# A change to a kernel

A Trainium2 kernel in raw Bass. Each change is traced through the code before it is run; then its result is given, and at the end why.

## The inputs

From the reference program:

~~~python
kernel_name = 'mk_prb_d1_jaxref_r8_cb12b9'
~~~

The reference program's inputs, by name, type and shape:

~~~text
L0_attn_x: float32 [2, 1024, 128]
L0_attn_wq: float32 [128, 1024]
L0_attn_wk_down: float32 [128, 64]
L0_attn_wv_down: float32 [128, 64]
L0_attn_wk_up: float32 [32, 128]
L0_attn_wv_up: float32 [32, 128]
L0_attn_wo: float32 [1024, 128]
L0_ffn_Wqkv: float32 [6, 128, 3072]
L0_ffn_q_scale: float32 [6, 64]
L0_ffn_k_scale: float32 [6, 64]
L0_ffn_Wo: float32 [6, 1024, 128]
L0_ffn_ln_g: float32 [6, 128]
L0_ffn_ln_b: float32 [6, 128]
L0_ffn_W1: float32 [6, 128, 682]
L0_ffn_b1: float32 [6, 682]
L0_ffn_W2: float32 [6, 341, 128]
L0_ffn_b2: float32 [6, 128]
~~~

## The kernel

This version passes the check below. Parts that the changes do not touch are left out, as marked.

~~~python
from contextlib import ExitStack
import numpy as np
import concourse.bass as bass
from concourse import mybir
F32 = mybir.dt.float32
ALU = mybir.AluOpType
ACT = mybir.ActivationFunctionType
AXX = mybir.AxisListType.X
P = 128
B, T, D = 2, 1024, 128
NT = T // P
TILES = B * NT
GH, KV, GD, LAT = 8, 2, 128, 32
REP = GH // KV
G_SCALE = float(GD) ** -0.5
DEPTH, LH, LD, WIN = 6, 16, 64, 32
HALF = LD // 2
NG = LH // 4
NP = LH // 2
NW = P // WIN
QK_SCALE = 8.0
FF = int(D * 4 * 2 / 3)
FJ = [(0, 128), (128, 128), (256, FF - 256)]
CH = 512
NC = B * T // CH
CR = 8
NEG = -1.0e30
C_ID, C_MEAN, C_CAUS, C_SEL, C_ONE, C_CAP, C_HALF = 0, 128, 256, 384, 896, 928, 928 + 64 * NT
C_N = C_HALF + 1
(V_QA, V_QB, V_KA, V_KB, V_NKA, V_NKB, V_G, V_B, V_B1A, V_B1G, V_B2) = 0, 1, 2, 3, 4, 5, 6, 7, 8, 11, 14
V_N = 15
def shape_constants():
    c = np.zeros((P, C_N), np.float32)
    i = np.arange(P)
    c[:, C_ID:C_ID + P] = np.eye(P)
    c[:, C_MEAN:C_MEAN + P] = 1.0 / D
    c[:, C_CAUS:C_CAUS + P] = np.where(i[None, :] <= i[:, None], 3.0e38, NEG)
    for g in range(NG):
        s = np.zeros((P, P), np.float32)
        s[32 * g + i // 32, i] = 1.0
        c[:, C_SEL + P * g:C_SEL + P * (g + 1)] = s
    c[i, C_ONE + i // 32] = 1.0
    r, k = i[:, None] % WIN, np.arange(2 * WIN)[None, :]
    inside = (k >= r) & (k <= r + WIN)
    for n in range(NT):
        ok = inside & ((i[:, None] >= WIN) | (k >= WIN)) if n == 0 else inside
        c[:, C_CAP + 64 * n:C_CAP + 64 * (n + 1)] = np.where(ok, 3.0e38, NEG)
    c[:, C_HALF] = -0.5
    f = np.float32
    half = np.arange(0, LD, 2, dtype=f)
    inv_freq = f(1.0) / np.power(f(10000.0), half / f(LD))
    t = np.arange(T, dtype=f)
    freqs = t[:, None] * inv_freq[None, :]
    base = (half + f(0.4 * LD)) / f(1.4 * LD)
    power = (t - f(T // 2)) / f(WIN // 2)
    scale = np.power(base[None, :], power[:, None])
    cos, sin = np.cos(freqs), np.sin(freqs)
    tabs = [cos * scale, sin * scale, cos / scale, sin / scale]
    tabs = np.stack([np.tile(x.T, (4, 1)) for x in tabs]).astype(f)
    return c, np.ascontiguousarray(tabs)
def build(nc, x, wq, wkd, wvd, wku, wvuT, wo, wqkv, lwo, w1, w2, par, cst_d, tab_d, out):
    ctx = ExitStack()
    with ctx:
        def sb(name, shape):
            return ctx.enter_context(nc.sbuf_tensor(name, shape, F32))
        def sem(name):
            return ctx.enter_context(nc.semaphore(name))
        cst = sb("cst", [P, C_N])
# ... lines 69 to 72 left out
        W2 = sb("W2", [P, 3, D])
        tabs = sb("tabs", [P, 2, 2, 2, T])
        ident = cst[:, C_ID:C_ID + P]
        meanw = cst[:, C_MEAN:C_MEAN + P]
        caus = cst[:, C_CAUS:C_CAUS + P]
        ones4 = cst[:, C_ONE:C_ONE + 32]
        def sel(g):
            return cst[:, C_SEL + P * g:C_SEL + P * (g + 1)]
        X = sb("X", [P, B, T + 1])
        X1 = sb("X1", [P, B, T + 1])
        res = sb("res", [P, TILES, D])
# ... lines 84 to 92 left out
        sq = sb("sq", [P, 2, CH])
        swp = sb("swp", [P, 2, CH])
        ssc = sb("ssc", [P, 2 * P])
        inv = sb("inv", [P, 2 * P])
        rq8 = sb("rq8", [P, 2, LH])
        prob = sb("prob", [P, 2, LH * 64])
        nmax = sb("nmax", [P, LH])
# ... lines 100 to 103 left out
        fs = sb("fs", [P, CH])
        xc = sb("xc", [P, CH])
        fsq = sb("fsq", [P, CH])
        rstd = sb("rstd", [P, CH])
        xn = sb("xn", [P, CH])
        gl = [ptile[:, 0:4, :].rearrange("p a b -> p (a b)"),
              ptile[:, 4:8, :].rearrange("p a b -> p (a b)"),
# ... lines 111 to 130 left out
        banks = ctx.enter_context(nc.psum_tensor("banks", [P, 8 * 512], F32))
        def bk(i):
            return banks[:, 512 * i:512 * i + 512]
        def two(i):
            return banks[:, 512 * i:512 * i + 1024]
        scores_ps = two(3).rearrange("p (h k) -> p h k", h=LH)
        outputs_ps = two(5).rearrange("p (h d) -> p h d", h=LH)
        counted = {
            "pe": ("ln_xT wvo_mm lq_mm lk_mm lkk_mm lvl_mm ls_mm lt_mm ly_mm lo_mm v_mm u_mm ss_mm rqT_mm "
                   "rkb_mm s_mm pt_mm pv_mm ot_mm wo_mm f_mu f_var f_a f_g f_out_mm fin_mm").split(),
            "act": ("xs_cp x_init wvo_cp lx_cp lq_cp lkl_cp lvl_cp ls_exp lt_cp ly_cp v_cp u_sq s_exp pt_cp ot_cp "
                   "f_sq f_gl").split(),
            "dve": ("lo_add st_bn st_ag st_eps ln_x ls_cap ls_max ls_neg ls_rec ls_nrm u_c u_s ss_cl rqT_cp k_nrm s_rq "
                   "s_cap s_max s_sub s_sum s_inv o_nrm wo_add tab_sc f_cp f_xc f_eps f_xn f_aff f_h x_new "
                   "fin_add").split(),
            "pool": ("st_pow zeroed u_rot ss_inv f_pow").split(),
        }
        s = {n: sem(n) for v in counted.values() for n in v}
        def credit(eng, name):
            for n in counted[name]:
                eng.sem_inc(s[n], CR)
        c_in, w_in, ffw_in, qkvw_in, tab_in = (sem(n) for n in ("c_in", "w_in", "ffw_in", "qkvw_in", "tab_in"))
# ... lines 153 to 155 left out
        def slots(eng, layer, slot):
            slot(layer, 0, 0, True, False, False)
            slot(layer, 0, 1, True, True, False)
            with eng.Fori(1, TILES // 2) as k:
                slot(layer, k, 0, True, True, True)
                slot(layer, k, 1, True, True, True)
            slot(layer, TILES // 2, 0, False, True, True)
            slot(layer, TILES // 2, 1, False, False, True)
        def column(n):
            return n * P + n // NT
# ... lines 166 to 168 left out
        def groups(i):
            return (i + 4) // 4
        def done_groups(j):
            return sum(groups(bodies[k][0]) for k in range(j))
        NTR = done_groups(len(bodies))
        @block.sync
        def _(sp):
            for q in kd_in + vd_in:
                sp.sem_inc(q, CR)
            sp.dma_start(cst[:, :], cst_d).then_inc(c_in, 16)
            sp.dma_start(res[:, :, :], x.rearrange("b (t p) d -> p (b t) d", p=P)).then_inc(xl_in, 16)
            sp.dma_start(gwo, wo.rearrange("(h p) n -> p h n", p=P)).then_inc(lat_w, 16)
            sp.dma_start(gwku, wku).then_inc(lat_w, 16)
            sp.dma_start(gwvu, wvuT).then_inc(lat_w, 16)
            with sp.Fori(0, B * KV) as it:
                kv = sp.snap(it % KV)
                sp.wait_ge(s["lvl_mm"], CR + it)
                sp.dma_start(gwq, wq[bass.ds(kv, 1), :, :].rearrange("a p n -> p (a n)")).then_inc(lat_wq, 16)
                sp.dma_start(gwk, wkd[bass.ds(kv, 1), :, :].rearrange("a p n -> p (a n)")).then_inc(lat_wq, 16)
                sp.dma_start(gwv, wvd[bass.ds(kv, 1), :, :].rearrange("a p n -> p (a n)")).then_inc(lat_wq, 16)
            def load_attention(layer):
                sp.dma_start(Wqkv[:, :], wqkv[bass.ds(layer, 1), :, :].rearrange("a p n -> p (a n)")).then_inc(qkvw_in, 16)
                sp.dma_start(Wo[:, :, :], lwo[bass.ds(layer, 1), :, :].rearrange("a (k p) n -> p (a k) n", p=P)).then_inc(qkvw_in, 16)
                for kind in range(2):
                    for fn in range(2):
                        for hf in range(2):
                            sp.dma_start(tabs[:, kind, fn, hf, :], tab_d[2 * kind + fn, :, :]).then_inc(tab_in, 16)
            sp.wait_ge(s["zeroed"], CR + 7)
            load_attention(0)
            with sp.Fori(0, DEPTH) as layer:
                sp.wait_ge(s["x_new"], CR + layer * NC + NC)
                sp.dma_start(parv[:, :], par[bass.ds(layer, 1), :, :].rearrange("a p n -> p (a n)")).then_inc(w_in, 16)
                sp.dma_start(W1[:, :], w1[bass.ds(layer, 1), :, :].rearrange("a p n -> p (a n)")).then_inc(ffw_in, 16)
                sp.dma_start(W2[:, :, :], w2[bass.ds(layer, 1), :, :, :].rearrange("a p k n -> p (a k) n")).then_inc(ffw_in, 16)
                def slot(layer, k, par_, a, b, c):
                    n = k * 2 + par_
                    G, GK = layer * TILES + n, layer * (TILES // 2) + k
                    if a:
                        sp.wait_ge(s["pv_mm"], CR + G - 1)
                        sp.wait_ge(s["v_cp"], CR + G * 2 + 2)
                        for o in range(2):
                            r = 64 * o
                            src = vs[:, par_, 512 * o:512 * (o + 1)]
                            prev = vs[:, 1 - par_, 512 * o:512 * (o + 1)]
                            for w in range(NW):
                                sp.dma_start(vd[par_][r + 32:r + 64, w, o, :], src[32 * w:32 * w + 32, :]).then_inc(vd_in[par_], 16)
                                before = src[32 * w - 32:32 * w, :] if w else prev[96:128, :]
                                sp.dma_start(vd[par_][r:r + 32, w, o, :], before).then_inc(vd_in[par_], 16)
                        sp.wait_ge(s["k_nrm"], CR + G * 2 + 2)
                        for h in range(4):
                            sp.dma_start(kd[par_][32 * h:32 * h + 32, :, h, :], kr[32 * h:32 * h + 32, :, :]).then_inc(kd_in[par_], 16)
                slots(sp, layer, slot)
                following = sp.snap((layer + 1) % DEPTH)
                sp.wait_ge(s["wo_mm"], CR + layer * TILES + TILES)
                sp.wait_ge(s["u_s"], CR + (layer + 1) * TILES * 4)
                load_attention(following)
            sp.wait_ge(qkvw_in, 32 * (DEPTH + 1))
            sp.wait_ge(tab_in, 128 * (DEPTH + 1))
            for g4 in range(TILES // 4):
                sp.wait_ge(s["fin_add"], CR + g4 + 1)
                sp.dma_start(out.rearrange("b (t p) d -> p (b t) d", p=P)[:, 4 * g4:4 * g4 + 4, :],
                             res[:, 4 * g4:4 * g4 + 4, :]).then_inc(out_in, 16)
            sp.wait_ge(out_in, 16 * (TILES // 4))
        @block.gpsimd
        def _(pool):
            credit(pool, "pool")
            pool.memset(X[:, :, 0:1], 0.0).then_inc(s["zeroed"], 1)
            pool.memset(X1[:, :, 0:1], 0.0).then_inc(s["zeroed"], 1)
            pool.memset(vs[:, 1, :], 0.0).then_inc(s["zeroed"], 1)
            pool.wait_ge(c_in, 16)
            pool.wait_ge(s["st_eps"], CR + 1)
            pool.tensor_tensor(rstd[:, 0:TILES], rstd[:, 32:32 + TILES],
                               cst[:, C_HALF:C_HALF + 1].to_broadcast([P, TILES]), ALU.pow).then_inc(s["st_pow"], 1)
            pool.wait_ge(s["lo_add"], CR + B * KV * NT)
            pool.wait_ge(lat_wq, 16 * 3 * B * KV)
            pool.wait_ge(s["lq_mm"], CR + B * KV * 8)
            for i in range(4):
                pool.memset(arena[:, 4096 * i:4096 * (i + 1)], 0.0).then_inc(s["zeroed"], 1)
            with pool.Fori(0, DEPTH) as layer:
                def slot(layer, k, par_, a, b, c):
                    n = k * 2 + par_
                    G, GK = layer * TILES + n, layer * (TILES // 2) + k
                    if not a:
                        return
                    for u in range(4):
                        pool.wait_ge(s["u_s"], CR + G * 4 + u + 1)
                        if u < 2:
                            dst = qr[:, par_, 4 * u:4 * u + 4, :]
                        else:
                            dst = kr[:, 4 * (u - 2):4 * (u - 2) + 4, :]
                        pool.tensor_tensor(dst, dst, swp[:, u % 2, :].rearrange("p (j t) -> p j t", j=4),
                                           ALU.add).then_inc(s["u_rot"], 1)
                    pool.wait_ge(s["ss_cl"], CR + G + 1)
                    pool.tensor_tensor(inv[:, :], ssc[:, :], cst[:, C_HALF:C_HALF + 1].to_broadcast([P, 2 * P]),
                                       ALU.pow).then_inc(s["ss_inv"], 1)
                slots(pool, layer, slot)
                for c in range(NC):
                    F = layer * NC + c
                    pool.wait_ge(s["f_eps"], CR + F + 1)
                    pool.tensor_tensor(rstd[:, :], rstd[:, :], cst[:, C_HALF:C_HALF + 1].to_broadcast([P, CH]),
                                       ALU.pow).then_inc(s["f_pow"], 1)
        @block.scalar
        def _(act):
            credit(act, "act")
            for g4 in range(TILES // 4):
                act.wait_ge(s["ln_xT"], CR + g4 + 1)
                b, t0 = divmod(4 * g4, NT)
                ins = act.activation(X[:, b, 1 + P * t0:1 + P * (t0 + 4)], bk(g4 % 2), ACT.Copy)
# ... lines 277 to 279 left out
            with act.Fori(0, B * KV) as it:
# ... lines 281 to 295 left out
                def exps(j):
                    J = it * len(bodies) + j
                    n = (bodies[j][0] + 1) * P
                    act.wait_ge(s["ls_neg"], CR + J + 1)
                    act.wait_ge(s["lt_mm"], CR + it * NTR + (done_groups(j - 1) if j >= 2 else 0))
                    act.activation(gp[:, j % 2, 0:n], two(2 * (j % 2))[:, 0:n], ACT.Exp, bias=gst[:, 8 + j % 2:9 + j % 2],
                                   scale=G_SCALE, accum_out=gst[:, 12 + j % 2:13 + j % 2]).then_inc(s["ls_exp"], 1)
                def evacuate(j):
                    i, h = bodies[j]
                    if h == 0:
                        act.wait_ge(s["ly_mm"], CR + it * NT + i)
                    for g in range(groups(i)):
                        k = done_groups(j) + g
                        act.wait_ge(s["lt_mm"], CR + it * NTR + k + 1)
                        nb = min(4, i + 1 - 4 * g)
                        act.activation(gpt[:, h, 4 * g:4 * g + nb, :],
                                       bk(4 + k % 2)[:, 0:P * nb].rearrange("p (k t) -> p k t", k=nb), ACT.Copy)\
                           .then_inc(s["lt_cp"], 1)
                    if h == REP - 1:
                        act.wait_ge(s["ly_mm"], CR + it * NT + i + 1)
                        act.wait_ge(s["lo_mm"], CR + it * NT + i)
                        act.activation(gy, bk(6)[:, 256:256 + P], ACT.Copy).then_inc(s["ly_cp"], 1)
                exps(0)
                for j in range(len(bodies)):
                    if j + 1 < len(bodies):
                        exps(j + 1)
                    evacuate(j)
            def shift(layer, n, par_):
                act.wait_ge(s["x_new"], CR + layer * NC + n // 4 + 1)
                act.wait_ge(s["u_mm"], CR + (layer * TILES + n) * 4 - 4)
                act.activation(xs[0:64, par_, :], Xf[0:64, bass.ds(column(n) + 1, P)], ACT.Copy).then_inc(s["xs_cp"], 1)
                act.activation(xs[64:128, par_, :], Xf[64:128, bass.ds(column(n), P)], ACT.Copy).then_inc(s["xs_cp"], 1)
            with act.Fori(0, DEPTH) as layer:
                def slot(layer, k, par_, a, b, c):
                    n = k * 2 + par_
                    G, GK = layer * TILES + n, layer * (TILES // 2) + k
# ... lines 332 to 347 left out
                    if b:
                        act.wait_ge(s["s_sub"], CR + G)
                        act.activation(prob[:, 1 - par_, :], prob[:, 1 - par_, :], ACT.Exp).then_inc(s["s_exp"], 1)
                    if c:
                        for i in range(2):
                            act.wait_ge(s["ot_mm"], CR + (G - 2) * 2 + i + 1)
                            act.activation(otile[:, 4 * i:4 * i + 4, :], bk(7 - 2 * i).rearrange("p (k t) -> p k t", k=4),
                                           ACT.Copy).then_inc(s["ot_cp"], 1)
                def square(G, u):
                    act.wait_ge(s["u_mm"], CR + G * 4 + u + 1)
                    act.wait_ge(s["ss_mm"], CR + G * 4 + u - 1)
                    act.activation(sq[:, u % 2, :], bk(u % 2), ACT.Square).then_inc(s["u_sq"], 1)
                slots(act, layer, slot)
                def ln_square(c):
                    F = layer * NC + c
                    act.wait_ge(s["f_xc"], CR + F + 1)
                    act.wait_ge(s["f_var"], CR + F)
                    act.activation(fsq[:, :], xc[:, :], ACT.Square).then_inc(s["f_sq"], 1)
                ln_square(0)
                for c in range(NC):
                    F = layer * NC + c
                    if c + 1 < NC:
                        ln_square(c + 1)
                    for j, (_, m) in enumerate(FJ):
                        act.wait_ge(s["f_g"], CR + F * 3 + j + 1)
                        act.wait_ge(s["f_h"], CR + F * 3 + j - 2)
                        act.activation(gl[j][0:m, :], bk(3 + j % 2)[0:m, :], ACT.Gelu,
                                       bias=parv[0:m, V_B1G + j:V_B1G + j + 1]).then_inc(s["f_gl"], 1)
        @block.vector
        def _(dve):
            credit(dve, "dve")
            dve.wait_ge(xl_in, 16)
            st6 = fsq[:, 0:6 * TILES].rearrange("p (t k) -> p t k", k=6)
            ag = fs[:, 0:2 * TILES].rearrange("p (t k) -> p t k", k=2)
            for t in range(TILES):
                dve.bn_stats(st6[:, t, :], res[:, t, :]).then_inc(s["st_bn"], 1)
            for t in range(TILES):
                dve.wait_ge(s["st_bn"], CR + t + 1)
                dve.bn_aggr(ag[:, t, :], st6[:, t, :]).then_inc(s["st_ag"], 1)
            dve.wait_ge(s["st_ag"], CR + TILES)
            dve.tensor_scalar(rstd[:, 32:32 + TILES], ag[:, :, 1], 1e-5, None, ALU.add).then_inc(s["st_eps"], 1)
            dve.wait_ge(s["st_pow"], CR + 1)
            xln = prob[:, :, :].rearrange("p a (t d) -> p (a t) d", d=D)
            for t in range(TILES):
                dve.tensor_scalar(xln[:, t, :], res[:, t, :], ag[:, t, 0:1], rstd[:, t:t + 1], ALU.subtract, ALU.mult)\
                   .then_inc(s["ln_x"], 1)
            dve.wait_ge(s["x_init"], CR + TILES // 4)
            dve.sem_inc(s["x_new"], NC)
            def add_out(it, i):
                tile = (it // KV) * NT + i
                r = res[:, bass.ds(tile, 1), :].rearrange("p a d -> p (a d)")
                dve.wait_ge(s["lo_mm"], CR + it * NT + i + 1)
                dve.tensor_tensor(r, bk(7)[:, 0:D], r, ALU.add).then_inc(s["lo_add"], 1)
            with dve.Fori(0, B * KV) as it:
                def peak(j):
                    i, h = bodies[j]
                    J = it * len(bodies) + j
                    n = (i + 1) * P
                    S = two(2 * (j % 2))
                    dve.wait_ge(s["ls_mm"], CR + J + 1)
                    dve.tensor_tensor(S[:, i * P:n], S[:, i * P:n], caus, ALU.min).then_inc(s["ls_cap"], 1)
                    dve.wait_ge(s["ls_cap"], CR + J + 1)
                    dve.reduce_max(gst[:, 4 + j % 2:5 + j % 2], S[:, 0:n], AXX).then_inc(s["ls_max"], 1)
                    dve.wait_ge(s["ls_max"], CR + J + 1)
                    dve.tensor_scalar(gst[:, 8 + j % 2:9 + j % 2], gst[:, 4 + j % 2:5 + j % 2], -G_SCALE, None, ALU.mult)\
                       .then_inc(s["ls_neg"], 1)
                def normalise(j):
                    J = it * len(bodies) + j
                    n = (bodies[j][0] + 1) * P
                    dve.wait_ge(s["ls_exp"], CR + J + 1)
                    dve.reciprocal(gst[:, 16 + j % 2:17 + j % 2], gst[:, 12 + j % 2:13 + j % 2]).then_inc(s["ls_rec"], 1)
                    dve.wait_ge(s["ls_rec"], CR + J + 1)
                    dve.tensor_scalar(gp[:, j % 2, 0:n], gp[:, j % 2, 0:n], gst[:, 16 + j % 2:17 + j % 2], None, ALU.mult)\
                       .then_inc(s["ls_nrm"], 1)
# ... lines 422 to 430 left out
            with dve.Fori(0, DEPTH) as layer:
                dve.wait_ge(w_in, layer * 16 + 16)
                dve.wait_ge(tab_in, layer * 128 + 128)
                dve.tensor_scalar(parv[:, V_NKA:V_NKA + 1], parv[:, V_QB:V_QB + 1], -1.0, None, ALU.mult).then_inc(s["tab_sc"], 1)
                dve.tensor_scalar(parv[:, V_NKB:V_NKB + 1], parv[:, V_KB:V_KB + 1], -1.0, None, ALU.mult).then_inc(s["tab_sc"], 1)
# ... lines 436 to 463 left out
                def slot(layer, k, par_, a, b, c):
                    n = k * 2 + par_
                    G, GK = layer * TILES + n, layer * (TILES // 2) + k
# ... lines 467 to 481 left out
                    if b:
                        cap = cst[:, bass.ds(((n - 1) % NT) * 64 + C_CAP, 64)]
                        dve.wait_ge(s["s_rq"], CR + G)
                        dve.tensor_tensor(sm3, sm3, cap.rearrange("p (o k) -> p o k", o=1).to_broadcast([P, LH, 64]),
                                          ALU.min).then_inc(s["s_cap"], 1)
                        dve.wait_ge(s["s_cap"], CR + G)
                        dve.reduce_max(nmax[:, :], sm3, AXX).then_inc(s["s_max"], 1)
                        dve.wait_ge(s["s_max"], CR + G)
                        dve.tensor_tensor(sm3, sm3, nmax[:, :].rearrange("p (h o) -> p h o", o=1).to_broadcast([P, LH, 64]),
                                          ALU.subtract).then_inc(s["s_sub"], 1)
                    if a:
                        dve.wait_ge(s["ss_mm"], CR + G * 4 + 4)
                        dve.tensor_scalar(ssc[:, :], bk(2)[:, 0:2 * P], 1e-24, None, ALU.max).then_inc(s["ss_cl"], 1)
                    if c:
                        dve.wait_ge(s["pv_mm"], CR + G - 1)
                        dve.wait_ge(s["s_inv"], CR + G - 1)
                        dve.tensor_tensor(osb[:, :, :], outputs_ps,
                                          den[:, par_, :].rearrange("p (h o) -> p h o", o=1).to_broadcast([P, LH, LD]),
                                          ALU.mult).then_inc(s["o_nrm"], 1)
                    if a:
                        dve.wait_ge(s["rqT_mm"], CR + G + 1)
                        dve.tensor_scalar(rq8[:, par_, :].rearrange("p (g h) -> p g h", g=NG),
                                          bk(2)[:, 0:P].rearrange("p (g h) -> p g h", g=NG)[:, :, 0:4], QK_SCALE, None,
                                          ALU.mult).then_inc(s["rqT_cp"], 1)
                    if b:
                        dve.wait_ge(s["s_exp"], CR + G)
                        dve.reduce_sum(den[:, 1 - par_, :], sm3, AXX).then_inc(s["s_sum"], 1)
                        dve.wait_ge(s["s_sum"], CR + G)
                        dve.reciprocal(den[:, 1 - par_, :], den[:, 1 - par_, :]).then_inc(s["s_inv"], 1)
                    if a:
                        dve.wait_ge(s["rkb_mm"], CR + G + 1)
# ... lines 513 to 524 left out
                def shifted(c):
                    F = layer * NC + c
                    b, t0 = divmod(c * CH, T)
                    dve.wait_ge(s["wo_add"], CR + layer * TILES + TILES)
                    dve.tensor_copy(fs[0:64, :], X1[0:64, b, 1 + t0:1 + t0 + CH]).then_inc(s["f_cp"], 1)
                    dve.tensor_copy(fs[64:128, :], X1[64:128, b, t0:t0 + CH]).then_inc(s["f_cp"], 1)
                    dve.wait_ge(s["f_mu"], CR + F + 1)
                    dve.wait_ge(s["f_cp"], CR + F * 2 + 2)
                    dve.tensor_tensor(xc[:, :], bk(2), fs[:, :], ALU.subtract).then_inc(s["f_xc"], 1)
                def variance(c):
                    F = layer * NC + c
                    dve.wait_ge(s["f_var"], CR + F + 1)
                    dve.tensor_scalar(rstd[:, :], bk(2), 1e-5, None, ALU.add).then_inc(s["f_eps"], 1)
                def affine(c):
                    F = layer * NC + c
                    dve.wait_ge(s["f_pow"], CR + F + 1)
                    dve.scalar_tensor_tensor(xn[:, :], xc[:, :], -1.0, rstd[:, :], ALU.mult, ALU.mult).then_inc(s["f_xn"], 1)
                    dve.wait_ge(s["f_xn"], CR + F + 1)
                    dve.tensor_scalar(xn[:, :], xn[:, :], parv[:, V_G:V_G + 1], parv[:, V_B:V_B + 1], ALU.mult, ALU.add)\
                       .then_inc(s["f_aff"], 1)
                def gated(c, j):
                    F = layer * NC + c
                    m = FJ[j][1]
                    dve.wait_ge(s["f_a"], CR + F * 3 + j + 1)
                    dve.wait_ge(s["f_gl"], CR + F * 3 + j + 1)
                    dve.wait_ge(s["f_out_mm"], CR + F)
                    dve.scalar_tensor_tensor(hb[j][0:m, :], bk(j % 2)[0:m, :], parv[0:m, V_B1A + j:V_B1A + j + 1],
                                             gl[j][0:m, :], ALU.add, ALU.mult).then_inc(s["f_h"], 1)
# ... lines 553 to 555 left out
                for c in range(NC):
                    F = layer * NC + c
# ... lines 558 to 577 left out
        def _(pe):
            credit(pe, "pe")
            def mm(o, l, r, start=True, stop=True):
                return pe.matmul(o, l, r, start=start, stop=stop)
# ... lines 582 to 619 left out
                def scores(j):
                    i, h = bodies[j]
                    n = (i + 1) * P
                    if j >= 2:
                        pe.wait_ge(s["ls_exp"], CR + it * len(bodies) + j - 1)
                    for k in range(0, n, 512):
                        w = min(512, n - k)
                        ins = mm(two(2 * (j % 2))[:, k:k + w], gq[:, h, P * i:P * i + P], gk[:, k:k + w])
                    ins.then_inc(s["ls_mm"], 1)
# ... lines 629 to 640 left out
                        pe.wait_ge(s["lt_cp"], CR + it * NTR + done_groups(j + 1))
# ... lines 642 to 648 left out
                def project(i):
                    pe.wait_ge(s["ly_cp"], CR + it * NT + i + 1)
                    pe.wait_ge(s["lo_add"], CR + it * NT + i)
                    mm(bk(7)[:, 0:D], gy, gvo[:, bass.ds(it % KV, 1), :].rearrange("p a n -> p (a n)")).then_inc(s["lo_mm"], 1)
# ... lines 653 to 663 left out
            with pe.Fori(0, DEPTH) as layer:
                def unit(G, par_, u):
                    if u < 2:
                        pe.wait_ge(s["v_cp"], CR + G * 2 + 1 + u)
                    else:
                        pe.wait_ge(s["u_s"], CR + G * 4 + u - 1)
                    for j in range(4):
                        w = Wqkv[:, (4 * u + j) * P:(4 * u + j + 1) * P]
                        ins = mm(bk(u % 2)[:, P * j:P * j + P], w, xs[:, par_, :])
                    ins.then_inc(s["u_mm"], 1)
                def square_sums(G, u):
                    if u == 0:
                        pe.wait_ge(s["k_nrm"], CR + G * 2)
                    pe.wait_ge(s["u_sq"], CR + G * 4 + u + 1)
                    for gg in range(2):
                        g = 2 * (u % 2) + gg
                        for a_ in range(2):
                            ins = mm(bk(2)[32 * g:32 * g + 32, P * (u // 2):P * (u // 2) + P], ones4,
                                     sq[:, u % 2, P * (2 * gg + a_):P * (2 * gg + a_ + 1)], a_ == 0, a_ == 1)
                    ins.then_inc(s["ss_mm"], 1)
                def slot(layer, k, par_, a, b, c):
                    n = k * 2 + par_
                    G, GK = layer * TILES + n, layer * (TILES // 2) + k
# ... lines 687 to 741 left out
                    if c:
                        pe.wait_ge(s["o_nrm"], CR + G - 1)
                        for i in range(2):
                            for k in range(4):
                                pr = 4 * i + k
                                ins = pe.transpose(bk(7 - 2 * i)[:, P * k:P * k + P],
                                                   osb[:, 2 * pr:2 * pr + 2, :].rearrange("p a d -> p (a d)"), ident)
                            ins.then_inc(s["ot_mm"], 1)
                    if a:
                        pe.wait_ge(s["ss_inv"], CR + G + 1)
                        pe.transpose(bk(2)[:, 0:P], inv[:, 0:P], ident).then_inc(s["rqT_mm"], 1)
                    if c:
                        pe.wait_ge(s["ot_cp"], CR + (G - 1) * 2)
                        for k in range(NP):
                            ins = mm(bk(6)[:, 0:P], Wo[:, k, :], otile[:, k, :], k == 0, k == NP - 1)
                        ins.then_inc(s["wo_mm"], 1)
                    if a:
                        pe.wait_ge(s["rqT_cp"], CR + G + 1)
                        for g in range(NG):
                            ins = mm(bk(2)[:, P * g:P * g + P], sel(g), inv[:, P:2 * P])
                        ins.then_inc(s["rkb_mm"], 1)
                pe.wait_ge(qkvw_in, layer * 32 + 32)
                slots(pe, layer, slot)
                def mean(c):
                    F = layer * NC + c
                    pe.wait_ge(s["f_cp"], CR + F * 2 + 2)
                    if c == 0:
                        pe.wait_ge(s["k_nrm"], CR + (layer + 1) * TILES * 2)
                        pe.wait_ge(ffw_in, layer * 32 + 32)
                    else:
                        pe.wait_ge(s["f_eps"], CR + F)
                    mm(bk(2), meanw, fs[:, :]).then_inc(s["f_mu"], 1)
                def var(c):
                    F = layer * NC + c
                    pe.wait_ge(s["f_sq"], CR + F + 1)
                    mm(bk(2), meanw, fsq[:, :]).then_inc(s["f_var"], 1)
                def up(c, j):
                    F = layer * NC + c
                    j0, m = FJ[j]
                    pe.wait_ge(s["f_aff"], CR + F + 1)
                    if c == 0 and j < 2:
                        pe.wait_ge(s["u_s"], CR + (layer + 1) * TILES * 4)
                        pe.wait_ge(s["s_rq"], CR + (layer + 1) * TILES)
                    pe.wait_ge(s["f_h"], CR + F * 3 + (j - 1 if j == 2 else 0))
                    mm(bk(3 + j % 2)[0:m, :], W1[:, FF + j0:FF + j0 + m], xn[:, :]).then_inc(s["f_g"], 1)
                    mm(bk(j % 2)[0:m, :], W1[:, j0:j0 + m], xn[:, :]).then_inc(s["f_a"], 1)
                mean(0)
                var(0)
                for c in range(NC):
                    F = layer * NC + c
                    more = c + 1 < NC
                    if more:
# ... lines 794 to 796 left out
                    if more:
                        var(c + 1)
                    up(c, 2)
                    if c == 0:
                        pe.wait_ge(s["wo_add"], CR + (layer + 1) * TILES)
                        pe.wait_ge(s["ot_cp"], CR + (layer + 1) * TILES * 2)
                    if c >= 2:
                        pe.wait_ge(s["x_new"], CR + NC + F - 1)
                    for j, (j0, m) in enumerate(FJ):
                        pe.wait_ge(s["f_h"], CR + F * 3 + j + 1)
# ... lines 807 to 816 left out
_OUT = ("out_0_dram", (B, T, D))
def kernel(L0_attn_x, L0_attn_wq, L0_attn_wk_down, L0_attn_wv_down, L0_attn_wk_up, L0_attn_wv_up, L0_attn_wo,
# ... lines 819 to 829 left out
    for col, src, half in ((V_QA, L0_ffn_q_scale, 0), (V_QB, L0_ffn_q_scale, 1), (V_KA, L0_ffn_k_scale, 0),
                           (V_KB, L0_ffn_k_scale, 1)):
        par[:, :, col] = np.tile(a(src)[:, HALF * half:HALF * (half + 1)], (1, 4))
# ... lines 833 to 836 left out
    cst, tabs = shape_constants()
    ins = {
        "x": a(L0_attn_x),
        "wq": a(L0_attn_wq).reshape(D, KV, REP * GD).transpose(1, 0, 2),
        "wkd": a(L0_attn_wk_down).reshape(D, KV, LAT).transpose(1, 0, 2),
        "wvd": a(L0_attn_wv_down).reshape(D, KV, LAT).transpose(1, 0, 2),
        "wku": a(L0_attn_wk_up),
# ... lines 844 to 855 left out
    for name, arr in ins.items():
        arr = np.ascontiguousarray(arr)
        arrays[f"in_{name}_dram"] = arr
        args.append(nc.dram_tensor(f"in_{name}_dram", arr.shape, mybir.dt.from_np(arr.dtype), kind="ExternalInput").ap())
    args.append(nc.dram_tensor(_OUT[0], _OUT[1], F32, kind="ExternalOutput").ap())
# ... lines 861 to 864 left out
~~~

## The check

Each version is built for the chip and then run in the instruction-level simulator with its race detector on. The run must end, and the outputs must be finite and agree with the reference within bounds. A version can fail by a data race, a semaphore race, a deadlock, NaN or inf, wrong values, a read of memory that it has not written, or a refusal by the build. The simulator fills memory that was never written with NaN and refuses most reads of bytes that still belong to an earlier tile.

## Change 1, to the kernel above

~~~diff
--- before.py
+++ after.py
@@ -25,27 +25,23 @@
 NC = B * T // CH
 CR = 8
 NEG = -1.0e30
-C_ID, C_MEAN, C_CAUS, C_SEL, C_ONE, C_CAP, C_HALF = 0, 128, 256, 384, 896, 928, 928 + 64 * NT
-C_N = C_HALF + 1
+C_ID, C_CEN, C_CAUS, C_ONE, C_CAP, C_MEAN = 0, 128, 256, 384, 416, 416 + 64 * NT
+C_N = C_MEAN + 1
 (V_QA, V_QB, V_KA, V_KB, V_NKA, V_NKB, V_G, V_B, V_B1A, V_B1G, V_B2) = 0, 1, 2, 3, 4, 5, 6, 7, 8, 11, 14
 V_N = 15
 def shape_constants():
     c = np.zeros((P, C_N), np.float32)
     i = np.arange(P)
     c[:, C_ID:C_ID + P] = np.eye(P)
-    c[:, C_MEAN:C_MEAN + P] = 1.0 / D
+    c[:, C_CEN:C_CEN + P] = np.eye(P) - 1.0 / D
+    c[:, C_MEAN] = 1.0 / D
     c[:, C_CAUS:C_CAUS + P] = np.where(i[None, :] <= i[:, None], 3.0e38, NEG)
-    for g in range(NG):
-        s = np.zeros((P, P), np.float32)
-        s[32 * g + i // 32, i] = 1.0
-        c[:, C_SEL + P * g:C_SEL + P * (g + 1)] = s
     c[i, C_ONE + i // 32] = 1.0
     r, k = i[:, None] % WIN, np.arange(2 * WIN)[None, :]
     inside = (k >= r) & (k <= r + WIN)
     for n in range(NT):
         ok = inside & ((i[:, None] >= WIN) | (k >= WIN)) if n == 0 else inside
         c[:, C_CAP + 64 * n:C_CAP + 64 * (n + 1)] = np.where(ok, 3.0e38, NEG)
-    c[:, C_HALF] = -0.5
     f = np.float32
     half = np.arange(0, LD, 2, dtype=f)
     inv_freq = f(1.0) / np.power(f(10000.0), half / f(LD))
@@ -73,11 +69,10 @@
         W2 = sb("W2", [P, 3, D])
         tabs = sb("tabs", [P, 2, 2, 2, T])
         ident = cst[:, C_ID:C_ID + P]
-        meanw = cst[:, C_MEAN:C_MEAN + P]
+        centre = cst[:, C_CEN:C_CEN + P]
+        meanw = cst[:, C_MEAN:C_MEAN + 1]
         caus = cst[:, C_CAUS:C_CAUS + P]
         ones4 = cst[:, C_ONE:C_ONE + 32]
-        def sel(g):
-            return cst[:, C_SEL + P * g:C_SEL + P * (g + 1)]
         X = sb("X", [P, B, T + 1])
         X1 = sb("X1", [P, B, T + 1])
         res = sb("res", [P, TILES, D])
@@ -93,7 +88,8 @@
         sq = sb("sq", [P, 2, CH])
         swp = sb("swp", [P, 2, CH])
         ssc = sb("ssc", [P, 2 * P])
-        inv = sb("inv", [P, 2 * P])
+        rs = sb("rs", [P, 4, 2 * LH])
+        rke = sb("rke", [P, NG, 4, HALF])
         rq8 = sb("rq8", [P, 2, LH])
         prob = sb("prob", [P, 2, LH * 64])
         nmax = sb("nmax", [P, LH])
@@ -104,7 +100,8 @@
         fs = sb("fs", [P, CH])
         xc = sb("xc", [P, CH])
         fsq = sb("fsq", [P, CH])
-        rstd = sb("rstd", [P, CH])
+        fr = sb("fr", [P, 4, NT])
+        fre = sb("fre", [P, 4, P])
         xn = sb("xn", [P, CH])
         gl = [ptile[:, 0:4, :].rearrange("p a b -> p (a b)"),
               ptile[:, 4:8, :].rearrange("p a b -> p (a b)"),
@@ -136,14 +133,14 @@
         scores_ps = two(3).rearrange("p (h k) -> p h k", h=LH)
         outputs_ps = two(5).rearrange("p (h d) -> p h d", h=LH)
         counted = {
-            "pe": ("ln_xT wvo_mm lq_mm lk_mm lkk_mm lvl_mm ls_mm lt_mm ly_mm lo_mm v_mm u_mm ss_mm rqT_mm "
-                   "rkb_mm s_mm pt_mm pv_mm ot_mm wo_mm f_mu f_var f_a f_g f_out_mm fin_mm").split(),
-            "act": ("xs_cp x_init wvo_cp lx_cp lq_cp lkl_cp lvl_cp ls_exp lt_cp ly_cp v_cp u_sq s_exp pt_cp ot_cp "
+            "pe": ("ln_xT wvo_mm lq_mm lk_mm lkk_mm lvl_mm ls_mm lt_mm ly_mm lo_mm v_mm u_mm ss_mm ssT_mm "
+                   "rkb_mm s_mm pt_mm pv_mm ot_mm wo_mm f_mu f_rb f_var f_a f_g f_out_mm fin_mm").split(),
+            "act": ("xs_cp x_init wvo_cp lx_cp lq_cp lkl_cp lvl_cp ls_exp lt_cp ly_cp v_cp u_sq s_exp pt_cp ot_cp ss_cp rk_cp f_re f_xc "
                    "f_sq f_gl").split(),
-            "dve": ("lo_add st_bn st_ag st_eps ln_x ls_cap ls_max ls_neg ls_rec ls_nrm u_c u_s ss_cl rqT_cp k_nrm s_rq "
-                   "s_cap s_max s_sub s_sum s_inv o_nrm wo_add tab_sc f_cp f_xc f_eps f_xn f_aff f_h x_new "
+            "dve": ("lo_add st_bn st_ag st_eps ln_x ls_cap ls_max ls_neg ls_rec ls_nrm u_c u_s rs_0 rs_n rs_f ss_cl rqT_cp k_nrm s_rq "
+                   "s_cap s_max s_sub s_sum s_inv o_nrm wo_add tab_sc f_cp f_eps f_xn f_aff f_h x_new "
                    "fin_add").split(),
-            "pool": ("st_pow zeroed u_rot ss_inv f_pow").split(),
+            "pool": ("zeroed u_rot").split(),
         }
         s = {n: sem(n) for v in counted.values() for n in v}
         def credit(eng, name):
@@ -235,10 +232,6 @@
             pool.memset(X[:, :, 0:1], 0.0).then_inc(s["zeroed"], 1)
             pool.memset(X1[:, :, 0:1], 0.0).then_inc(s["zeroed"], 1)
             pool.memset(vs[:, 1, :], 0.0).then_inc(s["zeroed"], 1)
-            pool.wait_ge(c_in, 16)
-            pool.wait_ge(s["st_eps"], CR + 1)
-            pool.tensor_tensor(rstd[:, 0:TILES], rstd[:, 32:32 + TILES],
-                               cst[:, C_HALF:C_HALF + 1].to_broadcast([P, TILES]), ALU.pow).then_inc(s["st_pow"], 1)
             pool.wait_ge(s["lo_add"], CR + B * KV * NT)
             pool.wait_ge(lat_wq, 16 * 3 * B * KV)
             pool.wait_ge(s["lq_mm"], CR + B * KV * 8)
@@ -258,15 +251,7 @@
                             dst = kr[:, 4 * (u - 2):4 * (u - 2) + 4, :]
                         pool.tensor_tensor(dst, dst, swp[:, u % 2, :].rearrange("p (j t) -> p j t", j=4),
                                            ALU.add).then_inc(s["u_rot"], 1)
-                    pool.wait_ge(s["ss_cl"], CR + G + 1)
-                    pool.tensor_tensor(inv[:, :], ssc[:, :], cst[:, C_HALF:C_HALF + 1].to_broadcast([P, 2 * P]),
-                                       ALU.pow).then_inc(s["ss_inv"], 1)
                 slots(pool, layer, slot)
-                for c in range(NC):
-                    F = layer * NC + c
-                    pool.wait_ge(s["f_eps"], CR + F + 1)
-                    pool.tensor_tensor(rstd[:, :], rstd[:, :], cst[:, C_HALF:C_HALF + 1].to_broadcast([P, CH]),
-                                       ALU.pow).then_inc(s["f_pow"], 1)
         @block.scalar
         def _(act):
             credit(act, "act")
@@ -320,6 +305,7 @@
                     if j + 1 < len(bodies):
                         exps(j + 1)
                     evacuate(j)
+            act.wait_ge(s["zeroed"], CR + 7)
             def shift(layer, n, par_):
                 act.wait_ge(s["x_new"], CR + layer * NC + n // 4 + 1)
                 act.wait_ge(s["u_mm"], CR + (layer * TILES + n) * 4 - 4)
@@ -348,11 +334,19 @@
                     if b:
                         act.wait_ge(s["s_sub"], CR + G)
                         act.activation(prob[:, 1 - par_, :], prob[:, 1 - par_, :], ACT.Exp).then_inc(s["s_exp"], 1)
+                    if a:
+                        act.wait_ge(s["ss_mm"], CR + G * 4 + 4)
+                        act.activation(ssc[:, :], bk(2)[:, 0:2 * P], ACT.Copy).then_inc(s["ss_cp"], 1)
                     if c:
                         for i in range(2):
                             act.wait_ge(s["ot_mm"], CR + (G - 2) * 2 + i + 1)
                             act.activation(otile[:, 4 * i:4 * i + 4, :], bk(7 - 2 * i).rearrange("p (k t) -> p k t", k=4),
                                            ACT.Copy).then_inc(s["ot_cp"], 1)
+                    if a:
+                        act.wait_ge(s["rs_n"], CR + (G + 1) * 11)
+                        act.activation(rke[:, :, :, :].rearrange("p g h r -> p (g h) r"),
+                                       rs[:, 2, LH:2 * LH].rearrange("p (h o) -> p h o", o=1).to_broadcast([P, LH, HALF]),
+                                       ACT.Copy).then_inc(s["rk_cp"], 1)
                 def square(G, u):
                     act.wait_ge(s["u_mm"], CR + G * 4 + u + 1)
                     act.wait_ge(s["ss_mm"], CR + G * 4 + u - 1)
@@ -360,15 +354,23 @@
                 slots(act, layer, slot)
                 def ln_square(c):
                     F = layer * NC + c
-                    act.wait_ge(s["f_xc"], CR + F + 1)
-                    act.wait_ge(s["f_var"], CR + F)
-                    act.activation(fsq[:, :], xc[:, :], ACT.Square).then_inc(s["f_sq"], 1)
+                    act.wait_ge(s["f_mu"], CR + F + 1)
+                    act.wait_ge(s["f_xn"], CR + F)
+                    act.activation(xc[:, :], bk(2), ACT.Copy).then_inc(s["f_xc"], 1)
+                    act.activation(fsq[:, :], bk(2), ACT.Square).then_inc(s["f_sq"], 1)
+                def spread_rstd(c):
+                    act.wait_ge(s["rs_f"], CR + (layer * NC + c + 1) * 11)
+                    act.activation(fre[:, :, :], fr[:, 2, 0:4].rearrange("p (t o) -> p t o", o=1).to_broadcast([P, 4, P]),
+                                   ACT.Copy).then_inc(s["f_re"], 1)
                 ln_square(0)
+                spread_rstd(0)
                 for c in range(NC):
                     F = layer * NC + c
                     if c + 1 < NC:
                         ln_square(c + 1)
                     for j, (_, m) in enumerate(FJ):
+                        if j == 2 and c + 1 < NC:
+                            spread_rstd(c + 1)
                         act.wait_ge(s["f_g"], CR + F * 3 + j + 1)
                         act.wait_ge(s["f_h"], CR + F * 3 + j - 2)
                         act.activation(gl[j][0:m, :], bk(3 + j % 2)[0:m, :], ACT.Gelu,
@@ -376,6 +378,19 @@
         @block.vector
         def _(dve):
             credit(dve, "dve")
+            def rsqrt(w, n, name, count):
+                x, h, y, q = (w[:, k, 0:n] for k in range(4))
+                dve.tensor_scalar(h, x, -0.5, None, ALU.mult).then_inc(s[name], 1)
+                dve.tensor_scalar(y.bitcast(mybir.dt.int32), x.bitcast(mybir.dt.int32), -0.5, float(0x5F3759DF),
+                                  ALU.mult, ALU.add).then_inc(s[name], 1)
+                for k in range(3):
+                    dve.wait_ge(s[name], count + 3 * k + 2)
+                    dve.tensor_tensor(q, y, y, ALU.mult).then_inc(s[name], 1)
+                    dve.wait_ge(s[name], count + 3 * k + 3)
+                    dve.tensor_tensor(q, q, h, ALU.mult).then_inc(s[name], 1)
+                    dve.wait_ge(s[name], count + 3 * k + 4)
+                    dve.scalar_tensor_tensor(y, q, 1.5, y, ALU.add, ALU.mult).then_inc(s[name], 1)
+                dve.wait_ge(s[name], count + 11)
             dve.wait_ge(xl_in, 16)
             st6 = fsq[:, 0:6 * TILES].rearrange("p (t k) -> p t k", k=6)
             ag = fs[:, 0:2 * TILES].rearrange("p (t k) -> p t k", k=2)
@@ -385,11 +400,12 @@
                 dve.wait_ge(s["st_bn"], CR + t + 1)
                 dve.bn_aggr(ag[:, t, :], st6[:, t, :]).then_inc(s["st_ag"], 1)
             dve.wait_ge(s["st_ag"], CR + TILES)
-            dve.tensor_scalar(rstd[:, 32:32 + TILES], ag[:, :, 1], 1e-5, None, ALU.add).then_inc(s["st_eps"], 1)
-            dve.wait_ge(s["st_pow"], CR + 1)
+            dve.tensor_scalar(rs[:, 0, 0:TILES], ag[:, :, 1], 1e-5, None, ALU.add).then_inc(s["st_eps"], 1)
+            dve.wait_ge(s["st_eps"], CR + 1)
+            rsqrt(rs, TILES, "rs_0", CR)
             xln = prob[:, :, :].rearrange("p a (t d) -> p (a t) d", d=D)
             for t in range(TILES):
-                dve.tensor_scalar(xln[:, t, :], res[:, t, :], ag[:, t, 0:1], rstd[:, t:t + 1], ALU.subtract, ALU.mult)\
+                dve.tensor_scalar(xln[:, t, :], res[:, t, :], ag[:, t, 0:1], rs[:, 2, t:t + 1], ALU.subtract, ALU.mult)\
                    .then_inc(s["ln_x"], 1)
             dve.wait_ge(s["x_init"], CR + TILES // 4)
             dve.sem_inc(s["x_new"], NC)
@@ -489,9 +505,6 @@
                         dve.wait_ge(s["s_max"], CR + G)
                         dve.tensor_tensor(sm3, sm3, nmax[:, :].rearrange("p (h o) -> p h o", o=1).to_broadcast([P, LH, 64]),
                                           ALU.subtract).then_inc(s["s_sub"], 1)
-                    if a:
-                        dve.wait_ge(s["ss_mm"], CR + G * 4 + 4)
-                        dve.tensor_scalar(ssc[:, :], bk(2)[:, 0:2 * P], 1e-24, None, ALU.max).then_inc(s["ss_cl"], 1)
                     if c:
                         dve.wait_ge(s["pv_mm"], CR + G - 1)
                         dve.wait_ge(s["s_inv"], CR + G - 1)
@@ -499,10 +512,14 @@
                                           den[:, par_, :].rearrange("p (h o) -> p h o", o=1).to_broadcast([P, LH, LD]),
                                           ALU.mult).then_inc(s["o_nrm"], 1)
                     if a:
-                        dve.wait_ge(s["rqT_mm"], CR + G + 1)
-                        dve.tensor_scalar(rq8[:, par_, :].rearrange("p (g h) -> p g h", g=NG),
-                                          bk(2)[:, 0:P].rearrange("p (g h) -> p g h", g=NG)[:, :, 0:4], QK_SCALE, None,
-                                          ALU.mult).then_inc(s["rqT_cp"], 1)
+                        dve.wait_ge(s["ssT_mm"], CR + G + 1)
+                        dve.wait_ge(s["rk_cp"], CR + G)
+                        dve.tensor_scalar(rs[:, 0, :].rearrange("p (g h) -> p g h", g=2 * NG),
+                                          bk(2)[:, 0:2 * P].rearrange("p (g h) -> p g h", g=2 * NG)[:, :, 0:4], 1e-24, None,
+                                          ALU.max).then_inc(s["ss_cl"], 1)
+                        dve.wait_ge(s["ss_cl"], CR + G + 1)
+                        rsqrt(rs, 2 * LH, "rs_n", CR + G * 11)
+                        dve.tensor_scalar(rq8[:, par_, :], rs[:, 2, 0:LH], QK_SCALE, None, ALU.mult).then_inc(s["rqT_cp"], 1)
                     if b:
                         dve.wait_ge(s["s_exp"], CR + G)
                         dve.reduce_sum(den[:, 1 - par_, :], sm3, AXX).then_inc(s["s_sum"], 1)
@@ -526,19 +543,20 @@
                     F = layer * NC + c
                     b, t0 = divmod(c * CH, T)
                     dve.wait_ge(s["wo_add"], CR + layer * TILES + TILES)
+                    dve.wait_ge(s["f_mu"], CR + F)
                     dve.tensor_copy(fs[0:64, :], X1[0:64, b, 1 + t0:1 + t0 + CH]).then_inc(s["f_cp"], 1)
                     dve.tensor_copy(fs[64:128, :], X1[64:128, b, t0:t0 + CH]).then_inc(s["f_cp"], 1)
-                    dve.wait_ge(s["f_mu"], CR + F + 1)
-                    dve.wait_ge(s["f_cp"], CR + F * 2 + 2)
-                    dve.tensor_tensor(xc[:, :], bk(2), fs[:, :], ALU.subtract).then_inc(s["f_xc"], 1)
                 def variance(c):
                     F = layer * NC + c
                     dve.wait_ge(s["f_var"], CR + F + 1)
-                    dve.tensor_scalar(rstd[:, :], bk(2), 1e-5, None, ALU.add).then_inc(s["f_eps"], 1)
+                    dve.wait_ge(s["f_re"], CR + F)
+                    dve.tensor_scalar(fr[:, 0, 0:4], bk(7)[:, 0:4], 1e-5, None, ALU.add).then_inc(s["f_eps"], 1)
+                    dve.wait_ge(s["f_eps"], CR + F + 1)
+                    rsqrt(fr, 4, "rs_f", CR + F * 11)
                 def affine(c):
                     F = layer * NC + c
-                    dve.wait_ge(s["f_pow"], CR + F + 1)
-                    dve.scalar_tensor_tensor(xn[:, :], xc[:, :], -1.0, rstd[:, :], ALU.mult, ALU.mult).then_inc(s["f_xn"], 1)
+                    dve.wait_ge(s["f_rb"], CR + F + 1)
+                    dve.tensor_tensor(xn[:, :], bk(7), xc[:, :], ALU.mult).then_inc(s["f_xn"], 1)
                     dve.wait_ge(s["f_xn"], CR + F + 1)
                     dve.tensor_scalar(xn[:, :], xn[:, :], parv[:, V_G:V_G + 1], parv[:, V_B:V_B + 1], ALU.mult, ALU.add)\
                        .then_inc(s["f_aff"], 1)
@@ -748,17 +766,18 @@
                                                    osb[:, 2 * pr:2 * pr + 2, :].rearrange("p a d -> p (a d)"), ident)
                             ins.then_inc(s["ot_mm"], 1)
                     if a:
-                        pe.wait_ge(s["ss_inv"], CR + G + 1)
-                        pe.transpose(bk(2)[:, 0:P], inv[:, 0:P], ident).then_inc(s["rqT_mm"], 1)
+                        pe.wait_ge(s["ss_cp"], CR + G + 1)
+                        pe.transpose(bk(2)[:, 0:P], ssc[:, 0:P], ident)
+                        pe.transpose(bk(2)[:, P:2 * P], ssc[:, P:2 * P], ident).then_inc(s["ssT_mm"], 1)
                     if c:
                         pe.wait_ge(s["ot_cp"], CR + (G - 1) * 2)
                         for k in range(NP):
                             ins = mm(bk(6)[:, 0:P], Wo[:, k, :], otile[:, k, :], k == 0, k == NP - 1)
                         ins.then_inc(s["wo_mm"], 1)
                     if a:
-                        pe.wait_ge(s["rqT_cp"], CR + G + 1)
+                        pe.wait_ge(s["rk_cp"], CR + G + 1)
                         for g in range(NG):
-                            ins = mm(bk(2)[:, P * g:P * g + P], sel(g), inv[:, P:2 * P])
+                            ins = pe.transpose(bk(2)[:, P * g:P * g + P], rke[:, g, :, :].rearrange("p h r -> p (h r)"), ident)
                         ins.then_inc(s["rkb_mm"], 1)
                 pe.wait_ge(qkvw_in, layer * 32 + 32)
                 slots(pe, layer, slot)
@@ -769,12 +788,24 @@
                         pe.wait_ge(s["k_nrm"], CR + (layer + 1) * TILES * 2)
                         pe.wait_ge(ffw_in, layer * 32 + 32)
                     else:
-                        pe.wait_ge(s["f_eps"], CR + F)
-                    mm(bk(2), meanw, fs[:, :]).then_inc(s["f_mu"], 1)
+                        pe.wait_ge(s["f_sq"], CR + F)
+                    mm(bk(2), centre, fs[:, :]).then_inc(s["f_mu"], 1)
                 def var(c):
                     F = layer * NC + c
                     pe.wait_ge(s["f_sq"], CR + F + 1)
-                    mm(bk(2), meanw, fsq[:, :]).then_inc(s["f_var"], 1)
+                    if c == 0:
+                        pe.wait_ge(s["ot_cp"], CR + (layer + 1) * TILES * 2)
+                    else:
+                        pe.wait_ge(s["f_xn"], CR + F)
+                    for k in range(4):
+                        ins = mm(bk(7)[:, k:k + 1], fsq[:, P * k:P * k + P], meanw)
+                    ins.then_inc(s["f_var"], 1)
+                def rstd_rows(c):
+                    F = layer * NC + c
+                    pe.wait_ge(s["f_re"], CR + F + 1)
+                    for k in range(4):
+                        ins = pe.transpose(bk(7)[:, P * k:P * k + P], fre[:, k, :], ident)
+                    ins.then_inc(s["f_rb"], 1)
                 def up(c, j):
                     F = layer * NC + c
                     j0, m = FJ[j]
@@ -787,6 +818,7 @@
                     mm(bk(j % 2)[0:m, :], W1[:, j0:j0 + m], xn[:, :]).then_inc(s["f_a"], 1)
                 mean(0)
                 var(0)
+                rstd_rows(0)
                 for c in range(NC):
                     F = layer * NC + c
                     more = c + 1 < NC
@@ -797,6 +829,8 @@
                     if more:
                         var(c + 1)
                     up(c, 2)
+                    if more:
+                        rstd_rows(c + 1)
                     if c == 0:
                         pe.wait_ge(s["wo_add"], CR + (layer + 1) * TILES)
                         pe.wait_ge(s["ot_cp"], CR + (layer + 1) * TILES * 2)
~~~

### Trace

1. Hunks in order.
- Constants: `C_SEL` and `C_HALF` go, `C_CEN` is a 128-column centring matrix, and `C_MEAN` becomes one column.
- Buffers: `inv` and `rstd` go; `rs`, `rke`, `fr`, `fre` come.
- Semaphores: `rqT_mm`, `st_pow`, `ss_inv`, `f_pow` go; `ssT_mm`, `f_rb`, `ss_cp`, `rk_cp`, `f_re`, `rs_0`, `rs_n`, `rs_f` come; `f_xc` moves to act.
- Pool: all `pow` work and its `c_in` wait go.
- Scalar: a `zeroed` wait, `ss_cp` and `rk_cp` in `slot`, new `ln_square`, `spread_rstd`.
- Vector: `rsqrt`, startup use, `ss_cl` moved after the transposes, `variance`, `affine`.
- PE: two transposes into bank 2, four transposes for `rkb_mm`, variance and rstd rows in bank 7.

2. Space. `C_N` was 928+512+1 = 1441 and is 416+512+1 = 929, which saves 512 floats. `inv` and `rstd` free 256+512. The new buffers take 128+512+32+512 = 1184. The net is 96 floats less per partition. Semaphores grow by four in the listed groups. These total under a hundred, and the chip has 256.

3. `rsqrt` values. h = -x/2, q = y·y·h, and y becomes (q+1.5)·y, which is the Newton step. The seed is bits·(-0.5)+0x5F3759DF. The integers go through fp32, so the seed loses bits below 2^24 precision, about 64 units in the last place. Three iterations remove both this and the seed's few percent. An input of 1e-24 is a normal float. The destination integer, about 1.6e9 or lower, fits int32.

4. `rsqrt` counts. Two increments come first, then three per round: 2+9 = 11. Round 0 waits count+2, +3, +4; round 1 waits +5, +6, +7; round 2 waits +8, +9, +10; the end waits +11. `rs_n` starts at CR+G·11, so G=0 ends at 19 and G=1 starts at 19. The x input is guarded by `st_eps`, `ss_cl` or `f_eps`. The Trainium skill (VectorE page) says DRAIN does not make a same-engine read-after-write safe; each dependent pair here has a wait.

5. Does the norm layout survive? `square_sums` writes rows 32g..32g+31 with `ones4`, heads at rows 32g+0..3, q in columns 0:128 and k in 128:256. All 128 rows are written, the other rows as zeros. Transposed, tokens are partitions and the head is column 32g+h. The view `g=2 * NG` of 256 columns taken `0:4` gives 32 values, q first. `rq8` takes 0:16 in (g h) order, as before. `rke[:,g]` holds heads 4g..4g+3 each repeated 32 times, and its transpose gives row i the value of head 4g+i//32. The old `sel(g)` product gave the same thing.

6. Bank 2 and its buffers in a slot. `ss_cp` waits `ss_mm` CR+4G+4. The transposes wait `ss_cp`. `ss_cl` waits `ssT_mm`. `rkb_mm` waits `rk_cp`, which waits `rs_n` (G+1)·11, after `ss_cl`. So no writer meets a reader. `ssc` is rewritten only after the next `ss_mm`, and matmuls complete in order, so the older transposes are done. `rke` is rewritten after `ssT_mm` of G, behind `rkb_mm` of G-1. `rs[:,2]` is guarded by `dve.wait_ge(s["rk_cp"], CR + G)`; at G=0 that is 8, the credit.

7. The PE no longer waits `rqT_cp`. Is `rq8` still ordered before its reader? The read is on vector in a later slot, in left-out lines. `k_nrm` of the same slot follows it on strict-FIFO vector, and sync's `kd` copies wait `k_nrm`. How the scores wait for `kd_in` is left out, but `b` work of slot G handles the previous tile, with many vector waits between. No gap appears in the printed lines.

8. Slot cycle. Vector does `s_sub`, `o_nrm`, `ss_cl`, `rsqrt`. Scalar does `s_exp`, `ss_cp`, `ot_cp`, `rk_cp`. PE does `ot_mm`, `ssT_mm`, `wo_mm`, `rkb_mm`. `ot_mm` needs `o_nrm`, before which vector waits nothing new. `wo_mm` needs `ot_cp`, ahead of `rk_cp`. `rkb_mm` needs `rk_cp`, which needs `rs_n`, which needs `ssT_mm`, earlier on PE. No loop closes.

9. Pool's removed chain. Startup once ran vector behind pool through `st_pow`, which ordered the memsets of `X` before later readers. Scalar now has `act.wait_ge(s["zeroed"], CR + 7)` ahead of `shift`, the reader of column 0. All seven memsets precede it, and pool's waits for them are on phase-one counts, so scalar does not block itself. `X1`'s column 0 is read after the `wo_add` wait, a chain which descends from scalar's `xs_cp`.

10. FFN arithmetic. `centre` is symmetric, so bank 2 holds x minus mean, and the -1.0 rightly goes. `mm(bk(7)[:, k:k + 1], fsq[...], meanw)` gives [128,1] variance per token. `fre` repeats each token's rstd over 128 columns, and its transpose gives rstd by column for every row. `xn` = bank 7 · `xc`, one PSUM operand, legal. The four starts into bank 7 clear bits only, as the Trainium skill's PSUM page says; nothing accumulates.

11. FFN reuse. `ln_square(c+1)` overwrites `xc` and `fsq` after `f_xn` CR+F, so affine c has read `xc`, and `f_rb` puts `f_var` before it. `mean(c+1)` waits `f_sq`, so bank 2's two scalar reads are done. `var(0)` waits all `ot_cp`; a later `var` waits `f_xn`. `rstd_rows` waits `f_re`, behind `f_eps`. `fs` is rewritten after `f_mu` CR+F. `fr[:,2]` waits `f_re`.

12. FFN cycle. Scalar puts `spread_rstd(c+1)` before Gelu j=2, so vector must run `variance(c+1)` before `gated(c,2)`. PE runs `var(c+1)` before `up(c,2)`. Vector's loop order is left out, as is the bank of `f_out_mm`; both stay unsettled. Affine 0 has no such dependence.

13. Weighing. No printed line gives a fault. The riskiest new access is bank 7, written by `var` and `rstd_rows` and read by vector; `pe.wait_ge(s["f_xn"], CR + F)` and the `ot_cp` wait close it. The left-out vector order and output bank keep some doubt. The forecast is that the version should pass.

Verdict before the run: it passes the check (chance of passing: 82 in 100).

### Result

The version passed the check.

## Why change 1 passed

A near version failed with a data race:

~~~text
RaceCondition: Single-core race (core 0)
READ(X) without proper synchronization with prior op WRITE(X) which is Pool instruction #5, but this READ is only synchronized with Pool instructions through #4.
Prior Instruction I-304 :  PL Memset out=[dt.float32@X_set:[[2050, 128], [1025, 2]]] mode=Const constant=0  update:S[zeroed]++1
Current Instruction I-924 : ACT Activation out=[dt.float32@xs_set+16384:[[256, 64], [1, 128]]] in=[dt.float32@X_set+131200:[[2050, 64], [1, 128]], 0, 1, 0] func=ActivationFunctionType.Copy  update:S[xs_cp]++1
~~~

From that version to this one:

~~~diff
--- before.py
+++ after.py
@@ -306,4 +306,5 @@
                         exps(j + 1)
                     evacuate(j)
+            act.wait_ge(s["zeroed"], CR + 7)
             def shift(layer, n, par_):
                 act.wait_ge(s["x_new"], CR + layer * NC + n // 4 + 1)
~~~

The easiest thing to lose was the order between the Pool memset of `X[:, :, 0:1]` and the scalar engine's first read of column 0. In the earlier kernel the memset stood ahead of the Pool `pow` that raised `st_pow`. Vector waited for `st_pow` before `ln_x`, and scalar's `x_init` work came behind that. The change removes `st_pow`, and the startup statistics now run on vector through `rsqrt(rs, TILES, "rs_0", CR)`, so that chain is gone.

The waits in `shift`, on `x_new` and on `u_mm`, carry nothing about the memset. The first `u_mm` wait is only 8 - 4 = 4, which the credit meets. Sync's `sp.wait_ge(s["zeroed"], CR + 7)` orders `load_attention(0)`, not this read.

The near version lacks only `act.wait_ge(s["zeroed"], CR + 7)`. Its message names the pair: the memset of `X_set` as Pool instruction #5 and the ACT copy at offset 131200. That offset is 64 · 2050, so partition 64, column 0, which is the second activation in `shift` for tile 0. With the wait in place, scalar stops until all 3 + 4 = 7 memsets have counted. The deciding rule comes from the message: a read needs a synchronised path from the prior write.

On a chip. No chip run of this version is shown, and a pass in the simulator leaves that open.

The trace in hindsight. The forecast was right. Step 9 decided it: it found that `st_pow` had ordered the memsets and named the scalar wait that replaces it. The near run confirms that risk, although step 13 ranked bank 7 higher.

Recounted: 512 + 256 + 512 - 1184 = 96 floats saved; eight semaphores added less four removed; 2 + 9 = 11 increments per `rsqrt`; 8 + 11 = 19.

Step 11 did not treat reuse of `fre`; `f_rb`, `f_xn`, `f_var`, `f_eps` and `rs_f` close it in turn. Step 7's reader of `rq8` and step 12's vector order and output bank rested on left-out lines. The pass settles these for the checker only.

To carry over. When a change removes a Pool instruction and its semaphore from a startup chain, list every earlier Pool write that the chain also ordered, such as a memset, and find for each first reader on another engine a wait that still covers it.
